# A change to a kernel

A Trainium2 kernel in Tile for eight cores. Each change is traced through the code before it is run; then its result is given, and at the end why.

## The inputs

From the reference program:

~~~python
kernel_name = 'mk_adaln_d1_jaxref_r4_a8c630'
_drawn_inputs = setup_float32
def setup_float32(seed: int=0):
    np.random.seed(seed)
    _w = jnp.asarray
    def _L0_attn_setup():
        import jax, jax.numpy as jnp
        import numpy as np
        B, S, DIM = (2, 512, 256)
        H, DH = (16, 64)
        WIN = 128
        key = jax.random.key(0)
        k1, k2, k3 = jax.random.split(key, 3)
        x = jax.random.normal(k1, (B, S, DIM), dtype=jnp.float32)
        Wqkv = jax.random.normal(k2, (DIM, 3 * H * DH), dtype=jnp.float32) * DIM ** (-0.5)
        Wout = jax.random.normal(k3, (H * DH, DIM), dtype=jnp.float32) * (H * DH) ** (-0.5)
        return {'x': x, 'Wqkv': Wqkv, 'Wout': Wout}
    _L0_attn_in = _L0_attn_setup()
    def _L0_ffn_setup():
        import math
        import jax, jax.numpy as jnp
        import numpy as np
        B, L, D, FF, E, K = (4, 512, 256, 1024, 8, 2)
        CAPACITY_FACTOR = 1.25
        T = B * L
        CAP = math.ceil(CAPACITY_FACTOR * T * K / E)
        key = jax.random.key(0)
        ks = jax.random.split(key, 7)
        return {'h': jax.random.normal(ks[0], (B, L, D), dtype=jnp.float32), 'gate_w': 0.02 * jax.random.normal(ks[1], (E, D), dtype=jnp.float32), 'gate_b': jnp.zeros((E,), dtype=jnp.float32), 'W1': 0.02 * jax.random.normal(ks[2], (E, D, FF), dtype=jnp.float32), 'b1': jnp.zeros((E, FF), dtype=jnp.float32), 'W2': 0.02 * jax.random.normal(ks[3], (E, FF, D), dtype=jnp.float32), 'b2': jnp.zeros((E, D), dtype=jnp.float32)}
    _L0_ffn_in = _L0_ffn_setup()
    _L0_c = _w((lambda *s: np.random.randn(*s).astype(np.float32) * 0.05)(2, 256))
    _L0_wmod = _w((lambda *s: np.random.randn(*s).astype(np.float32) * 0.05)(256, 6 * 256) * 256 ** (-0.5))
    _d = {'L0_attn_x': _L0_attn_in['x'], 'L0_attn_Wqkv': _L0_attn_in['Wqkv'], 'L0_attn_Wout': _L0_attn_in['Wout'], 'L0_ffn_gate_w': _L0_ffn_in['gate_w'], 'L0_ffn_gate_b': _L0_ffn_in['gate_b'], 'L0_ffn_W1': _L0_ffn_in['W1'], 'L0_ffn_b1': _L0_ffn_in['b1'], 'L0_ffn_W2': _L0_ffn_in['W2'], 'L0_ffn_b2': _L0_ffn_in['b2'], 'L0_c': _L0_c, 'L0_wmod': _L0_wmod}
    _x0 = _d['L0_attn_x']
    _d['L0_attn_x'] = jax.random.normal(jax.random.fold_in(jax.random.key(0), 1), (2, 2048, 256), dtype=_x0.dtype)
    del _x0
    return _d
def setup_float32(seed=0):
    import zlib
    import numpy as np
    out = dict(_drawn_inputs(seed))
    spreads = {'L0_ffn_gate_b': (0.0, 0.8), 'L0_ffn_b1': (0.0, 0.8), 'L0_ffn_b2': (0.0, 0.8)}
    factors = {'L0_ffn_gate_w': 5.811, 'L0_ffn_W1': 7.522, 'L0_ffn_W2': 6.024}
    for name, (base, spread) in spreads.items():
        noise = np.random.default_rng([zlib.crc32(name.encode()), seed]).standard_normal(out[name].shape)
        drawn = base * np.exp(spread * noise) if base else spread * noise
        out[name] = jnp.asarray(drawn.astype(out[name].dtype))
    for name, factor in factors.items():
        out[name] = (out[name] * factor).astype(out[name].dtype)
    return out
def setup_inputs():
    return {k: jnp.asarray(v).astype(jnp.bfloat16) for k, v in setup_float32(0).items()}
~~~

## The kernel

This version passes the check below. Parts that the changes do not touch are left out, as marked.

~~~python
from contextlib import ExitStack
import concourse.bass as bass
import concourse.tile as tile
from concourse import mybir
BF = mybir.dt.bfloat16
HF = mybir.dt.float16
F32 = mybir.dt.float32
U32 = mybir.dt.uint32
I32 = mybir.dt.int32
ACTF = mybir.ActivationFunctionType
ALU = mybir.AluOpType
AX = mybir.AxisListType
ENG = mybir.EngineType
# ... lines 14 to 19 left out
def kernel(tc, ins, outs):
# ... lines 21 to 24 left out
    W1, b1, W2, b2 = ins["L0_ffn_W1"], ins["L0_ffn_b1"], ins["L0_ffn_W2"], ins["L0_ffn_b2"]
# ... lines 26 to 30 left out
    with tc.sbuf_pool(name="const", bufs=1) as cp, tc.sbuf_pool(name="work", bufs=2) as wp, \
            ExitStack() as es:
        pools = {}
        def open_psum(**tags):
            if pools:
                pools["es"].close()
            pools["es"] = es.enter_context(ExitStack())
            pools["p"] = pools["es"].enter_context(tc.psum_pool(name="ps%d" % len(tags), bufs=1))
            pools["b"] = tags
        def psum(tag, shape, dt, name):
            return pools["p"].tile(shape, dt, name=name, tag=tag, bufs=pools["b"][tag])
        def ta():
            return "a" if "a" in pools["b"] else "x"
        open_psum(s=2, a=3, acc=1)
        nc.scalar.preload_act_table_set("natural_log_exp_and_others")
        x_sb = cp.tile([128, 5, 256], BF, name="x_sb")
        hs = ((q_s * 4 + 15) % 16) * 128
        nc.sync.dma_start(out=x_sb[:, 1:5, :], in_=x[0, bass.ds(q_s * 512, 512), :].rearrange("(n p) d -> p n d", p=128))
        nc.sync.dma_start(out=x_sb[:, 0, :], in_=x[0, bass.ds(hs, 128), :])
        cT = cp.tile([128, 2], BF, name="cT")
        nc.scalar.dma_start(out=cT[:], in_=c[0, :].rearrange("(k p) -> p k", p=128))
        wmod_sb = cp.tile([128, 2, 1536], BF, name="wmod_sb")
        wmod_r = wmod[:, :].rearrange("(k p) e -> p k e", p=128)
        nc.scalar.dma_start(out=wmod_sb[:, :, 0:512], in_=wmod_r[:, :, 0:512])
        wqkv_sb = cp.tile([128, 2, 3072], BF, name="wqkv_sb")
        for j in (2, 1, 0):
            nc.sync.dma_start(out=wqkv_sb[:, :, j * 1024:(j + 1) * 1024],
                              in_=Wqkv[:, j * 1024:(j + 1) * 1024].rearrange("(k p) e -> p k e", p=128))
        nc.sync.dma_start(out=wmod_sb[:, :, 512:1536], in_=wmod_r[:, :, 512:1536])
        wout_sb = cp.tile([128, 8, 256], BF, name="wout_sb")
        nc.sync.dma_start(out=wout_sb[:], in_=Wout[:, :].rearrange("(k p) e -> p k e", p=128))
        gw8 = cp.tile([8, 256], BF, name="gw8")
        nc.sync.dma_start(out=gw8[:], in_=gate_w[:, :])
        gbias = cp.tile([128, 8], BF, name="gbias")
# ... lines 65 to 72 stand in the diff
            nc.sync.dma_start(out=w1_sb[:, e], in_=W1[e].rearrange("(k p) f -> p k f", p=128))
            nc.sync.dma_start(out=w2_sb[:, e], in_=W2[e].rearrange("(k p) d -> p k d", p=128))
        ones_f = cp.tile([128, 128], F32, name="ones_f")
        nc.gpsimd.memset(ones_f[:], 1.0)
        ident = cp.tile([128, 128], F32, name="ident")
        nc.gpsimd.affine_select(out=ident[:], in_=ones_f[:], compare_op=ALU.is_equal, fill=0.0, base=0,
# ... lines 79 to 81 left out
        ident_b = cp.tile([128, 128], BF, name="ident_b")
        nc.vector.tensor_copy(ident_b[:], ident[:])
        ones_b = cp.tile([128, 128], BF, name="ones_b")
        nc.vector.memset(ones_b[:], 1.0)
        tri_b = cp.tile([128, 128], BF, name="tri_b")
        nc.gpsimd.affine_select(out=tri_b[:], in_=ones_b[:], compare_op=ALU.is_ge, fill=0.0, base=0,
                                pattern=[[1, 128]], channel_multiplier=-1)
        iota8 = cp.tile([128, 8], F32, name="iota8")
        nc.gpsimd.iota(iota8[:], pattern=[[1, 8]], base=0, channel_multiplier=0, allow_small_or_imprecise_dtypes=True)
        iotaS = cp.tile([128, 512], HF, name="iotaS")
        nc.gpsimd.iota(iotaS[:], pattern=[[1, 512]], base=0, channel_multiplier=0, allow_small_or_imprecise_dtypes=True)
        iota1 = cp.tile([128, 256], HF, name="iota1")
        nc.gpsimd.iota(iota1[:], pattern=[[1, 256]], base=1, channel_multiplier=0, allow_small_or_imprecise_dtypes=True)
# ... lines 95 to 119 left out
        scB = cp.tile([128, 2, 128], BF, name="scB")
        nc.vector.tensor_copy(scB[:], sc[:].unsqueeze(2).to_broadcast([128, 2, 128]))
        modT = cp.tile([128, 6, 2], F32, name="modT")
# ... lines 123 to 130 left out
        sa, sb = modT[:, 0, :], modT[:, 3, :]
        ca1 = cp.tile([128, 2], F32, name="ca1")
        cb1 = cp.tile([128, 2], F32, name="cb1")
        nc.vector.tensor_scalar(out=ca1[:], in0=modT[:, 1, :], scalar1=1.0, scalar2=None, op0=ALU.add)
        def gate(out_, in_, shape, name):
            sg = wp.tile(shape, F32, name="sg" + name, bufs=1)
            nc.vector.tensor_scalar(out=sg[:], in0=in_, scalar1=0.0, scalar2=None, op0=ALU.is_ge)
            nc.vector.tensor_scalar(out=sg[:], in0=sg[:], scalar1=2.0, scalar2=-1.0, op0=ALU.mult, op1=ALU.add)
            ab = wp.tile(shape, F32, name="ab" + name, bufs=1)
            nc.vector.tensor_tensor(out=ab[:], in0=in_, in1=sg[:], op=ALU.mult)
            nc.vector.tensor_scalar(out=ab[:], in0=ab[:], scalar1=0.25, scalar2=None, op0=ALU.max)
            nc.vector.tensor_tensor(out=out_, in0=ab[:], in1=sg[:], op=ALU.mult)
        def rows_gate(gi, name):
            gp = psum("a", [128, 512], F32, "gp")
            for k in range(2):
                nc.tensor.matmul(gp[:, 0:256], lhsT=scB[:, k, :], rhs=wmod_sb[:, k, gi * 256:(gi + 1) * 256],
                                 start=(k == 0), stop=(k == 1))
            g = cp.tile([128, 256], F32, name=name)
            gate(g[:], gp[:, 0:256], [128, 256], "r")
            return g
# ... lines 151 to 163 left out
        hT = cp.tile([128, 2, 640], HF, name="hT")
        for i in range(5):
            nc.vector.tensor_scalar(out=h_n[:, i, :], in0=x_sb[:, i, :], scalar1=mv1[:, i, 0:1], scalar2=rs1[:, i:i + 1],
                                    op0=ALU.subtract, op1=ALU.mult)
        for k in range(2):
            tp = psum("a", [128, 1024], HF, "tp")
            for i in range(5):
                nc.tensor.transpose(tp[:, i * 128:(i + 1) * 128], h_n[:, i, k * 128:(k + 1) * 128], ident_h[:])
            if k == 0:
                nc.scalar.activation(out=hT[:, k, :], in_=tp[:, 0:640], func=ACTF.Identity, scale=ca1[:, k:k + 1],
                                     bias=sa[:, k:k + 1])
            else:
                nc.vector.tensor_scalar(out=hT[:, k, :], in0=tp[:, 0:640], scalar1=ca1[:, k:k + 1], scalar2=sa[:, k:k + 1],
                                        op0=ALU.mult, op1=ALU.add)
        qT = cp.tile([128, 8, 512], HF, name="qT", tag="kq")
        kT = cp.tile([128, 8, 640], HF, name="kT")
        v_sb = cp.tile([128, 5, 16, 65], HF, name="v_sb")
        nc.gpsimd.memset(v_sb[:, :, :, 64:65], 1.0)
        nc.gpsimd.tensor_scalar(out=v_sb[:, 0, :, 64:65], in0=v_sb[:, 0, :, 64:65], scalar1=flag[:, 0:1], scalar2=None,
                                op0=ALU.mult)
        def v_half(j, hf):
            ps = psum("a", [128, 512], F32, "vps")
            for k in range(2):
                nc.tensor.matmul(ps[:], lhsT=hT[:, k, j * 128:(j + 1) * 128],
                                 rhs=wqkv_sb[:, k, 2048 + hf * 512:2048 + (hf + 1) * 512], start=(k == 0), stop=(k == 1))
            dst = v_sb[:, j, hf * 8:hf * 8 + 8, 0:64]
            src = ps[:].rearrange("p (h d) -> p h d", d=64)
            if j == 0:
                nc.vector.tensor_scalar(out=dst, in0=src, scalar1=flag[:, 0:1], scalar2=None, op0=ALU.mult)
            elif hf == 0:
# ... lines 194 to 218 stand in the diff
            sgn = 1 if b == 0 else -1
            nc.gpsimd.affine_select(out=msk[:, b, :], in_=ones_f[:], compare_op=ALU.is_ge, fill=0.0,
                                    base=(-1 if b == 0 else 0), pattern=[[-sgn, 128]], channel_multiplier=sgn)
        def attn_scores(hf, p):
            ps = psum("s", [128, 2, 512], F32, "sps")
            for (j, i0, i1, s0) in ((0, 0, 1, 0), (1, 0, 2, 1), (2, 1, 2, 3)):
                for h in range(2):
                    r = slice(h * 64, h * 64 + 64)
                    nc.tensor.matmul(ps[:, h, s0 * 128:(s0 + i1 - i0) * 128],
                                     lhsT=kT[r, p, (2 * hf + j) * 128:(2 * hf + j + 1) * 128],
                                     rhs=qT[r, p, (2 * hf + i0) * 128:(2 * hf + i1) * 128], start=True, stop=True)
            pt = wp.tile([128, 2, 2, 2, 128], HF, name="pt", bufs=4)
            nc.scalar.activation(out=pt[:].rearrange("p a b c d -> p a (b c d)"), in_=ps[:], func=ACTF.Exp, scale=0.125)
            for b in range(2):
                sgn = 1 if b == 0 else -1
                if b == 1 and hf == 1 and p % 2 == 0:
                    m = msk[:, b, :].unsqueeze(1).unsqueeze(1).to_broadcast([128, 2, 2, 128])
                    nc.vector.tensor_tensor(out=pt[:, :, :, b, :], in0=pt[:, :, :, b, :], in1=m, op=ALU.mult)
                else:
                    nc.gpsimd.affine_select(out=pt[:, :, :, b, :], in_=pt[:, :, :, b, :], compare_op=ALU.is_ge, fill=0.0,
                                            base=(-1 if b == 0 else 0), pattern=[[0, 2], [0, 2], [-sgn, 128]],
                                            channel_multiplier=sgn)
            return pt
        def attn_av(hf, p, pt):
            ops = psum("a", [128, 2, 2, 65], F32, "ops")
# ... lines 244 to 248 left out
            rec = rec_all[:, hf, p].unsqueeze(3)
            nc.vector.reciprocal(out=rec, in_=ops[:, :, :, 64:65])
            o = wp.tile([128, 2, 128], HF, name="o", bufs=4)
            nc.vector.tensor_tensor(out=o[:].rearrange("q i (h d) -> q i h d", d=64),
                                    in0=ops[:, :, :, 0:64], in1=rec.to_broadcast([128, 2, 2, 64]), op=ALU.mult)
            return o
        def attn_tr(hf, p, o):
            tp = psum("a", [128, 256], HF, "otp")
            for i in range(2):
                nc.tensor.transpose(tp[:, i * 128:(i + 1) * 128], o[:, i, :], ident_h[:])
            oT = wp.tile([128, 256], HF, name="oT", bufs=4)
            if p % 2 == 0:
                nc.scalar.copy(out=oT[:], in_=tp[:])
# ... lines 262 to 264 left out
        def attn_proj(p, oT, acc):
            for i in range(2):
                nc.tensor.matmul(acc[:, i, :], lhsT=oT[:, i * 128:(i + 1) * 128], rhs=woutg[:, p, :],
                                 start=(p == 0 and i == 0), stop=(p == 7 and i == 1), skip_group_check=True)
# ... lines 269 to 278 stand in the diff
            sbB = wp.tile([128, 2, 128], F32, name="sbB", bufs=1)
            for k in range(2):
                nc.tensor.transpose(ps[:, k * 8:(k + 1) * 8], gw8[:, k * 128:(k + 1) * 128], ident_b[0:8, 0:8])
            nc.vector.tensor_copy(gwTf[:].rearrange("p a b -> p (a b)"), ps[:, 0:16])
            for k in range(2):
                nc.vector.tensor_scalar(out=gwm[:, k, :], in0=gwTf[:, k, :], scalar1=cb1[:, k:k + 1], scalar2=None, op0=ALU.mult)
            nc.vector.tensor_copy(sbB[:], sb.unsqueeze(2).to_broadcast([128, 2, 128]))
            ps2 = psum("a", [128, 512], F32, "cstp")
            for k in range(2):
                nc.tensor.matmul(ps2[:, 0:8], lhsT=sbB[:, k, :], rhs=gwTf[:, k, :], start=(k == 0), stop=(k == 1))
# ... lines 289 to 299 stand in the diff
        lg = cp.tile([128, 4, 8], F32, name="lg")
        def post_x1(hf, acc):
            nc.vector.tensor_tensor(out=x1[:, 2 * hf:2 * hf + 2, :], in0=acc[:], in1=x_sb[:, 1 + 2 * hf:3 + 2 * hf, :], op=ALU.add)
        def post_ln(hf):
            st = wp.tile([128, 2, 6], F32, name="st")
            mv = wp.tile([128, 2, 2], F32, name="mv")
            for i in range(2):
                nc.vector.bn_stats(out=st[:, i, :], in_=x1[:, 2 * hf + i, :])
            for i in range(2):
                nc.vector.bn_aggr(out=mv[:, i, :], in_=st[:, i, :])
            rs2 = rstd(mv[:, :, 1], 2, "rs2")
# ... lines 311 to 317 stand in the diff
                for k in range(2):
                    nc.tensor.transpose(tq[:, (2 * i + k) * 128:(2 * i + k + 1) * 128], h2n[:, 2 * hf + i, k * 128:(k + 1) * 128], ident[:])
            h2T = wp.tile([128, 512], F32, name="h2T", bufs=1)
            nc.scalar.copy(out=h2T[:], in_=tq[:])
            return h2T
        def post_logits(hf, h2T):
            lp = psum(ta(), [128, 512], F32, "lp")
            for i in range(2):
                for k in range(2):
                    nc.tensor.matmul(lp[:, i * 8:i * 8 + 8], lhsT=h2T[:, (2 * i + k) * 128:(2 * i + k + 1) * 128], rhs=gwm[:, k, :],
                                     start=(k == 0), stop=(k == 1))
            nc.vector.tensor_tensor(out=lg[:, 2 * hf:2 * hf + 2, :], in0=lp[:, 0:16].rearrange("p (i e) -> p i e", i=2),
                                    in1=cstB[:].unsqueeze(1).to_broadcast([128, 2, 8]), op=ALU.add)
        m8 = cp.tile([128, 4, 8], F32, name="m8")
        ix = cp.tile([128, 4, 8], U32, name="ix")
        oh = cp.tile([128, 4, 3, 8], BF, name="oh")
        slot = cp.tile([128, 4, 2], F32, name="slot")
        prb = cp.tile([128, 4, 2], F32, name="prb")
        cum = cp.tile([128, 4, 24], F32, name="cum")
        cnt = cp.tile([128, 2, 24], F32, name="cnt")
        nb = [cp.tile([128, 2, 8], I32, name="nb%d" % h) for h in range(2)]
        def routing(hf):
            bl = slice(2 * hf, 2 * hf + 2)
            for i in range(2 * hf, 2 * hf + 2):
                nc.vector.max(out=m8[:, i, :], in_=lg[:, i, :])
                nc.vector.max_index(out=ix[:, i, :], in_max=m8[:, i, :], in_values=lg[:, i, :])
            nc.vector.tensor_tensor(out=oh[:, bl, 0:2, :], in0=ix[:, bl, 0:2].unsqueeze(3).to_broadcast([128, 2, 2, 8]),
                                    in1=iota8[:].unsqueeze(1).unsqueeze(1).to_broadcast([128, 2, 2, 8]), op=ALU.is_equal)
            nc.vector.tensor_tensor(out=oh[:, bl, 2, :], in0=oh[:, bl, 0, :], in1=oh[:, bl, 1, :], op=ALU.add)
            ps = psum(ta(), [128, 512], F32, "cps")
            f = lambda i: oh[:, 2 * hf + i].rearrange("p c e -> p (c e)")
            nc.tensor.matmul(ps[:, 48:72], lhsT=ones_b[:], rhs=f(0), start=True, stop=False)
            nc.tensor.matmul(ps[:, 48:72], lhsT=ones_b[:], rhs=f(1), start=False, stop=True)
            nc.tensor.matmul(ps[:, 0:24], lhsT=tri_b[:], rhs=f(0), start=True, stop=True)
            nc.tensor.matmul(ps[:, 24:48], lhsT=ones_b[:], rhs=f(0), start=True, stop=False)
            nc.tensor.matmul(ps[:, 24:48], lhsT=tri_b[:], rhs=f(1), start=False, stop=True)
            nc.vector.tensor_copy(cnt[:, hf, :], ps[:, 48:72])
            nc.vector.tensor_copy(cum[:, bl, :], ps[:, 0:48].rearrange("p (i f) -> p i f", i=2))
            n_e = cnt[:, hf, 16:24]
            inc = wp.tile([128, 8], F32, name="inc")
            zero8 = wp.tile([128, 8], F32, name="zero8")
            nc.vector.memset(zero8[:], 0.0)
            nc.vector.tensor_tensor_scan(out=inc[:], data0=n_e, data1=zero8[:], initial=0.0, op0=ALU.add, op1=ALU.add)
            nc.vector.tensor_tensor(out=inc[:], in0=inc[:], in1=n_e, op=ALU.subtract)
            nc.vector.tensor_scalar(out=nb[hf][:, 0, :], in0=n_e, scalar1=1.0, scalar2=None, op0=ALU.max)
            nc.vector.tensor_copy(nb[hf][:, 1, :], inc[:])
            sl = wp.tile([128, 2, 8], F32, name="sl")
            nc.vector.tensor_tensor(out=sl[:], in0=cum[:, bl, 16:24], in1=inc[:].unsqueeze(1).to_broadcast([128, 2, 8]), op=ALU.add)
            sl2 = wp.tile([128, 2, 2, 8], F32, name="sl2")
            nc.vector.tensor_tensor(out=sl2[:], in0=sl[:].unsqueeze(2).to_broadcast([128, 2, 2, 8]), in1=oh[:, bl, 0:2, :], op=ALU.mult)
            nc.vector.tensor_reduce(out=slot[:, bl, :], in_=sl2[:], op=ALU.add, axis=AX.X)
            nc.vector.tensor_scalar(out=slot[:, bl, :], in0=slot[:, bl, :], scalar1=-1.0, scalar2=None, op0=ALU.add)
        def probs(hf):
            bl = slice(2 * hf, 2 * hf + 2)
            ex = wp.tile([128, 2, 8], F32, name="ex")
            nc.vector.tensor_tensor(out=ex[:], in0=m8[:, bl, :], in1=m8[:, bl, 0:1].to_broadcast([128, 2, 8]), op=ALU.subtract)
            nc.scalar.activation(out=ex[:], in_=ex[:], func=ACTF.Exp)
            se = wp.tile([128, 2, 1], F32, name="se")
# ... lines 376 to 459 stand in the diff
            cnt2 = cp.tile([128, 16], F32, name="cnt2")
            nc.vector.tensor_tensor(out=cnt2[:], in0=cnt[:, 0, 0:16], in1=cnt[:, 1, 0:16], op=ALU.add)
            with tc.collective(replica_groups=[list(range(8))], shared_outs=[every[:]], sems=1) as cc:
# ... lines 463 to 468 stand in the diff
                                    in1=ltm[:].unsqueeze(1).to_broadcast([128, 16, 8]), op=ALU.mult)
            nc.vector.tensor_reduce(out=base[:], in_=ev2[:], op=ALU.add, axis=AX.X)
            base1 = cp.tile([128, 16], F32, name="base1")
            nc.vector.tensor_tensor(out=base1[:], in0=base[:], in1=cnt[:, 0, 0:16], op=ALU.add)
            pos = cp.tile([128, 4, 16], F32, name="pos")
            for hf, b in ((0, base), (1, base1)):
                bl = slice(2 * hf, 2 * hf + 2)
                nc.vector.tensor_tensor(out=pos[:, bl, :], in0=cum[:, bl, 0:16], in1=b[:].unsqueeze(1).to_broadcast([128, 2, 16]), op=ALU.add)
            nc.vector.tensor_scalar(out=pos[:], in0=pos[:], scalar1=CAP, scalar2=None, op0=ALU.is_le)
# ... lines 478 to 485 stand in the diff
            for i in range(2):
                b = 2 * hf + i
# ... lines 488 to 503 stand in the diff
                yt = psum("x", [128, 2, 256], BF, "ytp")
# ... lines 505 to 520 stand in the diff
        def send(hf, res):
            fin = cp.tile([128, 8, 512], BF, name="fin%d" % hf, tag="wqkv_sb" if hf == 0 else "kq")
            with tc.collective(replica_groups=[list(range(8))], shared_outs=[fin[:]], sems=1) as cc:
                (recv,) = cc.sems
                inc = cc.remote_dma_broadcast_einops(fin[:], res[:].rearrange("p i d -> p (i d)"), remote_sem=recv, repeat="R p f -> S p R f")
                cc.wait_inc(recv, inc, acquire=[fin[:]])
            for i in range(2):
                (nc.sync if i == 0 else nc.scalar).dma_start(out=of[:, :, 2 * hf + i, :], in_=fin[:, :, i * 256:(i + 1) * 256])
# ... lines 529 to 542 stand in the diff
            if 0 <= u < N:
                os_[u] = attn_av(*seq[u], pts.pop(u))
            u = t - 3
            if 0 <= u < N:
                oTs[u] = attn_tr(*seq[u], os_.pop(u))
            u = t - 4
            if 0 <= u < N:
                hf, p = seq[u]
                if p == 0:
                    accs[hf] = psum("acc", [128, 2, 256], F32, "acc")
                attn_proj(p, oTs.pop(u), accs[hf])
# ... lines 554 to 562 stand in the diff
                    nc.vector.tensor_scalar(out=cb1[:], in0=modT[:, 4, :], scalar1=1.0, scalar2=None, op0=ALU.add)
                    ga_b = rows_gate(2, "ga_b")
# ... lines 565 to 599 stand in the diff
~~~

## The check

Each version is built for the chip and then run in the instruction-level simulator with its race detector on. The run must end, and the outputs must be finite and agree with the reference within bounds. A version can fail by a data race, a semaphore race, a deadlock, NaN or inf, wrong values, a read of memory that it has not written, or a refusal by the build. The simulator fills memory that was never written with NaN and refuses most reads of bytes that still belong to an earlier tile. Tile gives a tile its slot at its first write; tiles of one tag take their slots in the order in which the code first writes them, while other ready work may be reordered; a deadlock over slots is found when the kernel is built.

## Change 1, to the kernel above

~~~diff
--- before.py
+++ after.py
@@ -65,8 +65,8 @@
         nc.sync.dma_start(out=gbias[:], in_=gate_b[:].rearrange("(o e) -> o e", o=1).to_broadcast([128, 8]))
         b1n = cp.tile([64, 128], BF, name="b1n")
         nc.sync.dma_start(out=b1n[:], in_=b1[:, :].rearrange("e (f p) -> (e f) p", p=128))
-        b2n = cp.tile([16, 128], BF, name="b2n")
-        nc.sync.dma_start(out=b2n[:], in_=b2[:, :].rearrange("e (k p) -> (e k) p", p=128))
+        b2n = cp.tile([8, 256], BF, name="b2n")
+        nc.sync.dma_start(out=b2n[:], in_=b2[:, :])
         w1_sb = cp.tile([128, 8, 2, 1024], BF, name="w1_sb")
         w2_sb = cp.tile([128, 8, 8, 256], BF, name="w2_sb")
         for e in range(8):
@@ -194,25 +194,19 @@
                 nc.vector.tensor_copy(dst, src)
             else:
                 nc.scalar.copy(out=dst, in_=src)
-        def k_halo(g):
-            ps = psum("a", [128, 512], F32, "khps")
-            for p4 in range(4):
-                p = g * 4 + p4
-                for k in range(2):
-                    nc.tensor.matmul(ps[:, p4 * 128:(p4 + 1) * 128], lhsT=wqkv_sb[:, k, 1024 + p * 128:1024 + (p + 1) * 128],
-                                     rhs=hT[:, k, 0:128], start=(k == 0), stop=(k == 1))
-            nc.vector.tensor_copy(kT[:, g * 4:g * 4 + 4, 0:128], ps[:].rearrange("p (a b) -> p a b", a=4))
-        def qk_pair(p):
+        def qk_pair(hf, p):
+            q0 = 256 * hf
             ps = psum("a", [128, 512], F32, "qps")
             for k in range(2):
-                nc.tensor.matmul(ps[:], lhsT=wqkv_sb[:, k, p * 128:(p + 1) * 128], rhs=hT[:, k, 128:640],
+                nc.tensor.matmul(ps[:, 0:256], lhsT=wqkv_sb[:, k, p * 128:(p + 1) * 128], rhs=hT[:, k, 128 + q0:384 + q0],
                                  start=(k == 0), stop=(k == 1))
-            nc.scalar.copy(out=qT[:, p, :], in_=ps[:])
+            nc.scalar.copy(out=qT[:, p, q0:q0 + 256], in_=ps[:, 0:256])
+            k0, k1 = (0, 384) if hf == 0 else (384, 640)
             ps = psum("a", [128, 512], F32, "kps")
             for k in range(2):
-                nc.tensor.matmul(ps[:], lhsT=wqkv_sb[:, k, 1024 + p * 128:1024 + (p + 1) * 128], rhs=hT[:, k, 128:640],
+                nc.tensor.matmul(ps[:, 0:k1 - k0], lhsT=wqkv_sb[:, k, 1024 + p * 128:1024 + (p + 1) * 128], rhs=hT[:, k, k0:k1],
                                  start=(k == 0), stop=(k == 1))
-            nc.vector.tensor_copy(kT[:, p, 128:640], ps[:])
+            nc.vector.tensor_copy(kT[:, p, k0:k1], ps[:, 0:k1 - k0])
         rec_all = cp.tile([128, 2, 8, 2, 2], F32, name="rec_all")
         msk = cp.tile([128, 2, 128], HF, name="msk")
         for b in range(2):
@@ -269,10 +263,21 @@
         gwm = cp.tile([128, 2, 8], F32, name="gwm")
         cstB = cp.tile([128, 8], F32, name="cstB")
         b1f = cp.tile([128, 8, 8], F32, name="b1f")
-        b2f = cp.tile([128, 8, 2], F32, name="b2f")
-        gbT = cp.tile([128, 2], F32, name="gbT")
-        b2g = cp.tile([128, 8, 2], F32, name="b2g")
+        b2g = cp.tile([8, 256], BF, name="b2g")
         woutg = cp.tile([128, 8, 256], HF, name="woutg")
+        cbR = cp.tile([128, 256], F32, name="cbR")
+        sbR = cp.tile([128, 256], F32, name="sbR")
+        def prep_rows():
+            gp = psum("a", [128, 512], F32, "gp")
+            for j, gi in enumerate((4, 3)):
+                for k in range(2):
+                    nc.tensor.matmul(gp[:, j * 256:j * 256 + 256], lhsT=scB[:, k, :], rhs=wmod_sb[:, k, gi * 256:(gi + 1) * 256],
+                                     start=(k == 0), stop=(k == 1))
+            nc.vector.tensor_scalar(out=cbR[:], in0=gp[:, 0:256], scalar1=1.0, scalar2=None, op0=ALU.add)
+            nc.vector.tensor_copy(sbR[:], gp[:, 256:512])
+            gb = rows_gate(5, "gb_b")
+            nc.vector.tensor_tensor(out=b2g[:], in0=b2n[:], in1=gb[0:8, :], op=ALU.mult)
+            return gb
         def prep_gate():
             ps = psum("a", [128, 512], BF, "gwp")
             gwTf = wp.tile([128, 2, 8], F32, name="gwTf", bufs=1)
@@ -289,11 +294,7 @@
             nc.vector.tensor_tensor(out=cstB[:], in0=ps2[:, 0:8], in1=gbias[:], op=ALU.add)
             ps3 = psum("a", [128, 512], BF, "bp")
             nc.tensor.transpose(ps3[:, 0:64], b1n[:], ident_b[0:64, 0:64])
-            nc.tensor.transpose(ps3[:, 64:80], b2n[:], ident_b[0:16, 0:16])
             nc.vector.tensor_copy(b1f[:].rearrange("p a b -> p (a b)"), ps3[:, 0:64])
-            nc.vector.tensor_copy(b2f[:].rearrange("p a b -> p (a b)"), ps3[:, 64:80])
-            gate(gbT[:], modT[:, 5, :], [128, 2], "t")
-            nc.vector.tensor_tensor(out=b2g[:], in0=b2f[:], in1=gbT[:].unsqueeze(1).to_broadcast([128, 8, 2]), op=ALU.mult)
         x1 = cp.tile([128, 4, 256], F32, name="x1")
         h2n = cp.tile([128, 4, 256], F32, name="h2n")
         h2b = cp.tile([128, 4, 256], BF, name="h2b")
@@ -311,7 +312,10 @@
             for i in range(2):
                 nc.vector.tensor_scalar(out=h2n[:, 2 * hf + i, :], in0=x1[:, 2 * hf + i, :], scalar1=mv[:, i, 0:1],
                                         scalar2=rs2[:, i:i + 1], op0=ALU.subtract, op1=ALU.mult)
-            nc.gpsimd.tensor_copy(h2b[:, 2 * hf:2 * hf + 2, :], h2n[:, 2 * hf:2 * hf + 2, :])
+            bl = slice(2 * hf, 2 * hf + 2)
+            hm_ = wp.tile([128, 2, 256], F32, name="hmod", bufs=1)
+            nc.gpsimd.tensor_tensor(out=hm_[:], in0=h2n[:, bl, :], in1=cbR[:].unsqueeze(1).to_broadcast([128, 2, 256]), op=ALU.mult)
+            nc.gpsimd.tensor_tensor(out=h2b[:, bl, :], in0=hm_[:], in1=sbR[:].unsqueeze(1).to_broadcast([128, 2, 256]), op=ALU.add)
         def post_tr(hf):
             tq = psum(ta(), [128, 512], F32, "tq")
             for i in range(2):
@@ -376,84 +380,107 @@
             nc.vector.tensor_reduce(out=se[:], in_=ex[:], op=ALU.add, axis=AX.X)
             nc.vector.reciprocal(out=se[:], in_=se[:])
             nc.vector.tensor_tensor(out=prb[:, bl, :], in0=ex[:, :, 0:2], in1=se[:].to_broadcast([128, 2, 2]), op=ALU.mult)
-        ybT = [[cp.tile([128, 768], BF, name="ybT%d%d" % (h, k)) for k in range(2)] for h in range(2)]
-        yps = {}
-        def ffn_psum():
-            open_psum(x=3, h=3, y0=1, y1=1)
-            for k in range(2):
-                yps[k] = psum("y%d" % k, [128, 256], F32, "y%d" % k)
-                nc.vector.memset(yps[k][:], 0.0)
-        def experts(hf):
-            posr = wp.tile([128, 2, 8], F32, name="posr")
-            nc.vector.tensor_tensor(out=posr[:], in0=cum[:, 2 * hf:2 * hf + 2, 16:24], in1=oh[:, 2 * hf:2 * hf + 2, 2, :], op=ALU.mult)
-            why = "the counts and bases of 256 tokens, clamped on DVE"
-            engs = {"pe": (nc.tensor, ENG.PE), "act": (nc.scalar, ENG.Activation), "dve": (nc.vector, ENG.DVE)}
-            ns = {key: nc.values_load_multi_w_load_instructions(nb[hf][0:1, 0, :], engines=[et], min_val=1, max_val=256,
+        ybT = [cp.tile([128, 2, 768], BF, name="ybT%d" % h) for h in range(2)]
+        ytiles = []
+        engs = {"pe": (nc.tensor, ENG.PE), "act": (nc.scalar, ENG.Activation), "dve": (nc.vector, ENG.DVE)}
+        one_i = cp.tile([1, 2], I32, name="one_i")
+        nc.vector.memset(one_i[:], 1)
+        nc.vector.memset(one_i[:, 1:2], 256)
+        why = "constants, or counts and bases of 256 tokens"
+        consts = {key: nc.values_load_multi_w_load_instructions(one_i[0:1, :], engines=[et], min_val=1, max_val=256,
                                                                 skip_runtime_bounds_check_because=why)[1]
                   for key, (_, et) in engs.items()}
-            _, bact = nc.values_load_multi_w_load_instructions(nb[hf][0:1, 1, :], engines=[ENG.Activation], min_val=0, max_val=512,
-                                                               skip_runtime_bounds_check_because=why)
-            shp = {key: {} for key in engs}
-            def shapes(e):
-                for key, (eng, _) in engs.items():
-                    shp[key][e] = eng.shape_register(hf * 8 + e)
-                    eng.move_shape([shp[key][e]], [[(1, ns[key][e])]])
-            def gather(e):
-                shapes(e)
-                spe, sact, sdve = shp["pe"][e], shp["act"][e], shp["dve"][e]
-                ohe = []
+        def ffn_psum():
+            open_psum(x=2, h=4, y0=1, y1=1)
+            for j in range(2):
+                y = psum("y%d" % j, [128, 2, 256], F32, "y%d" % j)
+                nc.vector.memset(y[:], 0.0)
+                ytiles.append(y)
+        class Experts:
+            def __init__(self, hf):
+                self.hf = hf
+                self.shp = {}
+                self.ohe, self.xg, self.hm = {}, {}, {}
+            def load(self):
+                hf = self.hf
+                self.posr = wp.tile([128, 2, 8], F32, name="posr")
+                nc.vector.tensor_tensor(out=self.posr[:], in0=cum[:, 2 * hf:2 * hf + 2, 16:24], in1=oh[:, 2 * hf:2 * hf + 2, 2, :], op=ALU.mult)
+                ld = lambda r, et, lo, hi: nc.values_load_multi_w_load_instructions(
+                    nb[hf][0:1, r, :], engines=[et], min_val=lo, max_val=hi, skip_runtime_bounds_check_because=why)[1]
+                self.ns = {key: ld(0, engs[key][1], 1, 256) for key in ("dve", "pe", "act")}
+                self.base = ld(1, ENG.Activation, 0, 512)
+            def pick(self, e):
+                for key in ("dve", "pe", "act"):
+                    eng = engs[key][0]
+                    one, step = consts[key]
+                    n = self.ns[key][e]
+                    r = (e % 4) * 2
+                    self.shp[key, e] = eng.shape_register(r)
+                    if key == "dve":
+                        self.shp["dve2", e] = eng.shape_register(r + 1)
+                        eng.move_shape([self.shp[key, e], self.shp["dve2", e]], [[(one, n)], [(step, 2), (one, n)]])
+                    else:
+                        eng.move_shape([self.shp[key, e]], [[(one, n)]])
+                sdve = self.shp["dve", e]
+                self.ohe[e] = []
                 for i in range(2):
                     o = wp.tile([128, 256], BF, name="ohe%d" % i, bufs=3)
                     nc.vector.tensor_scalar(out=o[:].shape_from_register(sdve), in0=iota1[:].shape_from_register(sdve),
-                                            scalar1=posr[:, i, e:e + 1], scalar2=None, op0=ALU.is_equal)
-                    ohe.append(o)
-                xg = []
+                                            scalar1=self.posr[:, i, e:e + 1], scalar2=None, op0=ALU.is_equal)
+                    self.ohe[e].append(o)
+            def gather(self, e):
+                hf, spe = self.hf, self.shp["pe", e]
+                ps = psum("x", [128, 2, 256], F32, "xps")
+                ohe = self.ohe.pop(e)
                 for k in range(2):
-                    ps = psum("x", [128, 256], F32, "xps")
                     for i in range(2):
-                        nc.tensor.matmul(ps[:].shape_from_register(spe), lhsT=h2b[:, 2 * hf + i, k * 128:(k + 1) * 128],
+                        nc.tensor.matmul(ps[:, k, :].shape_from_register(spe), lhsT=h2b[:, 2 * hf + i, k * 128:(k + 1) * 128],
                                          rhs=ohe[i][:].shape_from_register(spe), start=(i == 0), stop=(i == 1))
-                    xk = wp.tile([128, 256], BF, name="xg%d" % k, bufs=2)
-                    nc.vector.tensor_scalar(out=xk[:].shape_from_register(sdve), in0=ps[:].shape_from_register(sdve),
-                                            scalar1=cb1[:, k:k + 1], scalar2=sb[:, k:k + 1], op0=ALU.mult, op1=ALU.add)
-                    xg.append(xk)
-                return xg
-            def mm1(e, xg):
-                spe, sact, sdve = shp["pe"][e], shp["act"][e], shp["dve"][e]
-                hm = []
+                xg = wp.tile([128, 2, 256], BF, name="xg", bufs=3)
+                s2 = self.shp["dve2", e]
+                nc.vector.tensor_copy(xg[:].shape_from_register(s2), ps[:].shape_from_register(s2))
+                self.xg[e] = xg
+            def mm1(self, e):
+                spe, sact, sdve = self.shp["pe", e], self.shp["act", e], self.shp["dve", e]
+                xg = self.xg.pop(e)
+                self.hm[e] = []
                 for f in range(8):
                     o = psum("h", [128, 256], F32, "hps")
                     for k in range(2):
                         nc.tensor.matmul(o[:].shape_from_register(spe), lhsT=w1_sb[:, e, k, f * 128:(f + 1) * 128],
-                                         rhs=xg[k][:].shape_from_register(spe), start=(k == 0), stop=(k == 1))
+                                         rhs=xg[:, k, :].shape_from_register(spe), start=(k == 0), stop=(k == 1))
                     m = wp.tile([128, 256], BF, name="hm%d" % f, bufs=2)
-                    if f in (0, 3, 6):
+                    if f % 2 == 0:
                         nc.scalar.activation(out=m[:].shape_from_register(sact), in_=o[:].shape_from_register(sact),
                                              func=ACTF.Relu, bias=b1f[:, e, f:f + 1])
                     else:
                         nc.vector.tensor_scalar(out=m[:].shape_from_register(sdve), in0=o[:].shape_from_register(sdve),
                                                 scalar1=b1f[:, e, f:f + 1], scalar2=0.0, op0=ALU.add, op1=ALU.max)
-                    hm.append(m)
-                return hm
-            def mm2(e, hm):
-                spe = shp["pe"][e]
+                    self.hm[e].append(m)
+            def mm2(self, e):
+                spe = self.shp["pe", e]
+                hm = self.hm.pop(e)
+                y = ytiles[e % 2]
                 for k in range(2):
-                    yp = yps[k]
                     for f in range(8):
-                        nc.tensor.matmul(yp[:].shape_from_register(spe), lhsT=w2_sb[:, e, f, k * 128:(k + 1) * 128],
+                        nc.tensor.matmul(y[:, k, :].shape_from_register(spe), lhsT=w2_sb[:, e, f, k * 128:(k + 1) * 128],
                                          rhs=hm[f][:].shape_from_register(spe), start=(f == 0), stop=(f == 7))
-                    nc.scalar.activation(out=ybT[hf][k][:, bass.ds(bact[e], 256)], in_=yp[:], func=ACTF.Identity,
-                                         scale=gbT[:, k:k + 1], bias=b2g[:, e, k:k + 1])
-            xg = gather(0)
-            hm_prev = None
-            for e in range(8):
-                nxt = gather(e + 1) if e < 7 else None
-                hm = mm1(e, xg)
-                if hm_prev is not None:
-                    mm2(e - 1, hm_prev)
-                xg, hm_prev = nxt, hm
-                yield
-            mm2(7, hm_prev)
+                nc.scalar.copy(out=ybT[self.hf][:, :, bass.ds(self.base[e], 256)], in_=y[:])
+            def start(self):
+                self.load()
+                self.pick(0)
+                self.pick(1)
+                self.gather(0)
+            def step(self, e):
+                if e + 2 < 8:
+                    self.pick(e + 2)
+                if e + 1 < 8:
+                    self.gather(e + 1)
+                self.mm1(e)
+                if e > 0:
+                    self.mm2(e - 1)
+            def finish(self):
+                self.mm2(7)
         every = cp.tile([128, 8, 16], F32, name="every")
         cw = cp.tile([128, 4, 2], F32, name="cw")
         def exchange_counts():
@@ -463,6 +490,8 @@
                 (recv,) = cc.sems
                 inc = cc.remote_dma_broadcast_einops(every[:], cnt2[:], remote_sem=recv, repeat="R p f -> S p R f")
                 cc.wait_inc(recv, inc, acquire=[every[:]])
+        wsum = cp.tile([128, 4, 8], BF, name="wsum")
+        def keep_weights():
             base = cp.tile([128, 16], F32, name="base")
             ev2 = cp.tile([128, 16, 8], F32, name="ev2")
             nc.vector.tensor_tensor(out=ev2[:], in0=every[:].rearrange("p r f -> p f r"),
@@ -478,8 +507,12 @@
             nc.vector.tensor_tensor(out=pos[:], in0=pos[:], in1=oh[:, :, 0:2, :].rearrange("p i c e -> p i (c e)"), op=ALU.mult)
             nc.vector.tensor_reduce(out=cw[:], in_=pos[:].rearrange("p i (c e) -> p i c e", c=2), op=ALU.add, axis=AX.X)
             nc.vector.tensor_tensor(out=cw[:], in0=cw[:], in1=prb[:], op=ALU.mult)
+            ws = wp.tile([128, 4, 2, 8], F32, name="ws", bufs=1)
+            nc.vector.tensor_tensor(out=ws[:], in0=oh[:, :, 0:2, :], in1=cw[:].unsqueeze(3).to_broadcast([128, 4, 2, 8]), op=ALU.mult)
+            nc.vector.tensor_tensor(out=wsum[:], in0=ws[:, :, 0, :], in1=ws[:, :, 1, :], op=ALU.add)
         res = cp.tile([128, 4, 256], BF, name="res")
         ohT = [cp.tile([128, 4, 256], BF, name="ohT%d" % h) for h in range(2)]
+        wsT = [cp.tile([8, 256], BF, name="wsT%d" % h) for h in range(2)]
         def weights(hf):
             ohs = wp.tile([128, 2, 512], BF, name="ohw", bufs=1)
             oht = wp.tile([128, 2, 512], BF, name="ohw2", bufs=1)
@@ -488,16 +521,19 @@
                 nc.vector.tensor_scalar(out=ohs[:, i, :], in0=iotaS[:], scalar1=slot[:, b, 0:1], scalar2=cw[:, b, 0:1], op0=ALU.is_equal, op1=ALU.mult)
                 nc.vector.tensor_scalar(out=oht[:, i, :], in0=iotaS[:], scalar1=slot[:, b, 1:2], scalar2=cw[:, b, 1:2], op0=ALU.is_equal, op1=ALU.mult)
                 nc.vector.tensor_tensor(out=ohs[:, i, :], in0=ohs[:, i, :], in1=oht[:, i, :], op=ALU.add)
+            return ohs
+        def weights_tr(hf, ohs):
             for j in range(2):
                 wps = psum("x", [128, 2, 256], BF, "wps")
                 for s in range(2):
                     for i in range(2):
                         q = 2 * j + s
                         nc.tensor.transpose(wps[:, s, i * 128:(i + 1) * 128], ohs[:, i, q * 128:(q + 1) * 128], ident_b[:])
-                if j == 0:
-                    nc.scalar.copy(out=ohT[hf][:, 0:2, :], in_=wps[:])
-                else:
-                    nc.vector.tensor_copy(ohT[hf][:, 2:4, :], wps[:])
+                nc.scalar.copy(out=ohT[hf][:, 2 * j:2 * j + 2, :], in_=wps[:])
+            wps = psum("x", [8, 256], BF, "wps8")
+            for i in range(2):
+                nc.tensor.transpose(wps[:, i * 128:(i + 1) * 128], wsum[:, 2 * hf + i, :], ident_b[:])
+            nc.vector.tensor_copy(wsT[hf][:], wps[:])
         def combine(hf):
             yb = wp.tile([128, 4, 256], BF, name="yb", bufs=1)
             for j in range(2):
@@ -505,16 +541,14 @@
                 for s in range(2):
                     for k in range(2):
                         q = 2 * j + s
-                        nc.tensor.transpose(yt[:, s, k * 128:(k + 1) * 128], ybT[hf][k][:, q * 128:(q + 1) * 128], ident_b[:])
-                if j == 0:
-                    nc.scalar.copy(out=yb[:, 0:2, :], in_=yt[:])
-                else:
-                    nc.vector.tensor_copy(yb[:, 2:4, :], yt[:])
+                        nc.tensor.transpose(yt[:, s, k * 128:(k + 1) * 128], ybT[hf][:, k, q * 128:(q + 1) * 128], ident_b[:])
+                nc.vector.tensor_tensor(out=yb[:, 2 * j:2 * j + 2, :], in0=yt[:], in1=gb_b[:].unsqueeze(1).to_broadcast([128, 2, 256]), op=ALU.mult)
             res = wp.tile([128, 2, 256], BF, name="res%d" % hf, bufs=1)
             for i in range(2):
-                ps = psum("x", [128, 256], F32, "fps")
+                ps = psum("h", [128, 256], F32, "fps")
+                nc.tensor.matmul(ps[:], lhsT=wsT[hf][:, i * 128:(i + 1) * 128], rhs=b2g[:], start=True, stop=False)
                 for s in range(4):
-                    nc.tensor.matmul(ps[:], lhsT=ohT[hf][:, s, i * 128:(i + 1) * 128], rhs=yb[:, s, :], start=(s == 0), stop=(s == 3))
+                    nc.tensor.matmul(ps[:], lhsT=ohT[hf][:, s, i * 128:(i + 1) * 128], rhs=yb[:, s, :], start=False, stop=(s == 3))
                 nc.vector.tensor_tensor(out=res[:, i, :], in0=ps[:], in1=x1[:, 2 * hf + i, :], op=ALU.add)
             return res
         of = out[:, :, :].rearrange("b s d -> (b s) d").rearrange("(r i p) d -> p r i d", r=8, p=128)
@@ -529,14 +563,12 @@
         for j in range(3):
             for h in range(2):
                 v_half(j, h)
-        for g in range(2):
-            k_halo(g)
         seq = [(hf, p) for hf in range(2) for p in range(8)]
         pts, os_, oTs, accs = {}, {}, {}, {}
         N = len(seq)
         def at(t):
-            if t + 1 < 8:
-                qk_pair(t + 1)
+            if t + 1 < N:
+                qk_pair(*seq[t + 1])
             if t < N:
                 pts[t] = attn_scores(*seq[t])
             u = t - 2
@@ -554,9 +586,9 @@
                 if p == 7:
                     post_x1(hf, accs[hf])
                     post_ln(hf)
-        h2T = None
+        ex0, ex1 = Experts(0), Experts(1)
         with tc.manual_schedule(engines={ENG.PE}):
-            qk_pair(0)
+            qk_pair(0, 0)
             for t in range(N + 4):
                 if t == 1:
                     mod_cols(4, 12)
@@ -565,35 +597,50 @@
                     for q in range(2):
                         nc.gpsimd.tensor_tensor(out=woutg[:, 4 * q:4 * q + 4, :], in0=wout_sb[:, 4 * q:4 * q + 4, :],
                                                 in1=ga_b[:].unsqueeze(1).to_broadcast([128, 4, 256]), op=ALU.mult)
-                if t == 3:
+                if t == 2:
                     prep_gate()
+                    gb_b = prep_rows()
                 if 4 <= t < 8:
                     v_half(3 + (t - 4) // 2, t % 2)
                 at(t)
+                if t == 13:
+                    h2T = post_tr(0)
                 if t == 14:
-                    h2T = post_tr(0)
-                if t == 16:
                     post_logits(0, h2T)
                     routing(0)
         ffn_psum()
-        g0 = experts(0)
-        next(g0)
-        h2T = post_tr(1)
-        next(g0)
-        post_logits(1, h2T)
-        routing(1)
-        probs(0)
-        probs(1)
-        exchange_counts()
-        for _ in g0:
-            pass
-        weights(0)
-        g1 = experts(1)
-        next(g1)
-        res0 = combine(0)
-        send(0, res0)
-        for j, _ in enumerate(g1):
-            if j == 2:
-                weights(1)
-        res1 = combine(1)
+        with tc.manual_schedule(engines={ENG.PE, ENG.DVE, ENG.Activation}):
+            ex0.start()
+            for e in range(8):
+                ex0.step(e)
+                if e == 0:
+                    h2T = post_tr(1)
+                if e == 1:
+                    post_logits(1, h2T)
+                    routing(1)
+                if e == 2:
+                    probs(0)
+                    probs(1)
+                    exchange_counts()
+            ex1.load()
+            ex0.finish()
+            ex1.pick(0)
+            ex1.pick(1)
+            ex1.gather(0)
+            for e in range(8):
+                ex1.step(e)
+                if e == 0:
+                    keep_weights()
+                    w0 = weights(0)
+                if e == 1:
+                    weights_tr(0, w0)
+                if e == 2:
+                    res0 = combine(0)
+                    send(0, res0)
+                if e == 3:
+                    w1 = weights(1)
+                if e == 4:
+                    weights_tr(1, w1)
+            ex1.finish()
+            res1 = combine(1)
         send(1, res1)
~~~

### Trace

1. Hunks in order.
 - `b2n` becomes `[8, 256]`, one plain DMA.
 - `k_halo` goes; `qk_pair(hf, p)` does half the queries and 384 or 256 keys, on tag "a".
 - `b2f`, `gbT` go; `b2g` is `[8, 256]` BF; `prep_rows` makes `cbR`, `sbR`, `gb_b`.
 - `post_ln` makes a modulated `h2b` on GpSimd through `hmod`.
 - `experts` becomes class `Experts`: shape registers `(e % 4) * 2` and +1, one `xps` and one `xg` per expert, y tiles by `e % 2`, tags x=2, h=4, y0, y1.
 - `keep_weights` splits off; `wsum`, `wsT` are new; `weights_tr` splits off; `combine` adds a K=8 matmul.
 - The loop runs PE, DVE and Activation in manual order.

2. Does every key column exist before it is read? `k0, k1 = (0, 384) if hf == 0 else (384, 640)`. Scores for hf=0 read `kT` blocks 0 to 2, columns 0..383. hf=1 reads blocks 2 to 4, columns 256..639, so 256..383 come from the hf=0 call of the same p. `qk_pair(0, 0)` precedes the loop, and `at(t)` issues `seq[t+1]` up to t=14, which is (1,7). Queries are `hT` columns 128+q0 to 384+q0, matching `qT` q0..q0+255. Values 3 and 4 arrive at t=4..7, while hf=1 AV begins at t=10. `ps[:, 0:256]` and `ps[:, 0:k1 - k0]` are exactly what the matmuls wrote. Covered.

3. Modulation rows. `enumerate((4, 3))` puts scale in `gp[:, 0:256]` and shift in 256:512; `cbR` adds 1.0. The old gather used `cb1` (modT 4, plus 1) and `sb` (modT 3), so the algebra agrees. The second column group's start clears written bits for the whole bank, but the first group is finished and the Trainium skill's PSUM page says bits, not data, are cleared. `prep_rows` is at t=2; `post_ln(0)` is at t=11. `cb1` is written at t=1, before `prep_gate` at t=2. GpSimd operands `h2n`, `cbR`, `hm_`, `sbR`, `h2b` all sit in SBUF, and each core reads its own partitions. Legal.

4. Bias path. Formerly each row was gb·y + gb·b2, then weighted. Now `yb` is y times `gb_b`, and `wsT.T @ b2g` adds the sum of weight·b2·gb. `wsum[t, e]` adds both choices' `cw` under their one-hot, after the capacity mask. `wsT` is `[8, 256]`, `b2g` is `[8, 256]`, both from partition 0; the output is `[128, 256]`. The transpose of `wsum[:, b, :]`, `[128, 8]`, lands in an `[8, 128]` BF region, the input dtype. The accumulation starts at the bias matmul and stops at s=3. Equal up to rounding.

5. Banks. First pool: `s` is two banks by 2, plus 3 and 1: eight. Second: 2+4+1+1, and `[128, 2, 256]` F32 is 2048 bytes, one bank: eight. In `gather`, k=0 ends before k=1 starts; in `mm2` likewise, and the bit clear harms no open group. They fit.

6. Can shape registers be overwritten early? pick(0)→0,1; pick(1)→2,3; step 0 picks 2→4,5; step 1 picks 3→6,7; step 2 picks 4→0,1, after `mm2(0)` in step 1 on PE and after the relus of expert 0 on ACT and DVE. Step e writes group (e+2)%4 while live groups are e-1, e and e+1: distinct. At the join, `ex0.finish` uses group 3; ex1 picks 0 and 1, then 2, and reaches 3 only in step 1. Manual order on all three engines keeps that sequence.

7. The two-dimensional shape `[(step, 2), (one, n)]` has step 256 in elements, right for both `xg` and `ps`, whose k stride is 256 elements. `one_i` holds 1 and 256, and the limits are 1..256. Whether `move_shape` takes a register step beside an immediate count cannot be read from the printed code; it stays unproved.

8. Does NaN enter through columns past n? `xg`, `hm` and `o` are written and read with the same n. `y[:]` is read in full by `nc.scalar.copy`, but `ffn_psum` memsets both y tiles, and later residue is finite. ACT writes `ybT[:, :, base:base+256]` with base ≤512 into 768. Counts of 256 tokens sum to 512, ascending writes overwrite each tail, and the last one reaches at least 512. `combine` reads 0..511. Closed by those bounds.

9. Slot cycles in manual order.
 - PE: gather(0), gather(1), mm1(0), tq, gather(2), mm1(1), mm2(0).
 - DVE: pick(0), pick(1), xg copy 0, pick(2), copy 1, odd relus.
 - Copy 1 waits for gather(1), which PE issues before mm1(0), so no wait points backward.
 - `ohe` has 3 slots: expert 3's pick needs gather(0) done, which is earlier.
 - `hm` has 2: mm1(2) needs mm2(0), in step 1. The y tile for expert 2 needs ACT's copy of expert 0, also in step 1.
 - h=4: f=4 waits for the first of the relus of f=0 to f=3 to free a slot; on each engine the relus follow in f order.
 - `weights_tr` takes three x tiles; the third waits for ACT's first copy, whose transposes precede. `ohw` has one slot: `weights(1)` at e=3 follows `weights_tr(0)` at e=1.
 No cycle appears.

10. Cross-core waits. `exchange_counts` reads only local `cnt`; `keep_weights` consumes `every` in ex1 step 0. `send(0)` puts an ACT DMA behind the receive, so ACT may stall there, but each core's broadcast depends on its own `combine(0)`, issued earlier. `fin0` takes the `wqkv_sb` slot, last read at t=14; `fin1` takes `qT`'s, last read at t=15. No circular wait.

11. Space, in bytes per partition.
 - Weights `w1`, `w2`: 65536. `wqkv`, `wmod`, `wout`, `woutg`: 26624. `x_sb`, `hT` and `h_n` (taken as HF): 7680. `qT`, `kT`, `v_sb`: 28832.
 - `x1`, `h2n`, `h2b`: 10240. `ybT`, `ohT`, `wsT`, `res`: 13312. Four row tiles: 4096.
 - Remaining constants: about 10250. Const total: about 166600.
 - Work: `pt` 8192, `o` and `oT` 4096, `hm` 8192, `ohe` and `xg` 6144, `ohw` pair 4096, `hmod` and `h2T` 4096, `yb` and results 4096, gate pair 2048, rest about 2700: about 43700.
 The sum is about 210300 against about 208 KiB (the Trainium skill's SBUF page gives 224 − 16 KiB). On the printed tiles it fits by roughly 2.5 KB. Left-out lines appear to hold only small tiles; this is the narrowest margin.

12. Registers. `ex1.load()` runs while `ex0.base[7]` is still wanted on ACT: 16 new, 2 constants and 1 old. The limit is not stated by the Trainium skill; the added pressure is small.

13. Weighing: no certain fault was found. The riskiest new access is the full-bank read of `y[:]`, closed by `nc.vector.memset(y[:], 0.0)`; shape-register reuse closes by the modulo-4 distance. What remains is a build refusal over space or over the register-valued step. The forecast is a pass.

Verdict before the run: it passes the check (chance of passing: 77 in 100).

### Result

The version passed the check.

## Why change 1 passed

A near version read memory that it had not written, or went out of bounds:

~~~text
concourse.bass_interp.WorkerFailure: Worker process crashed during simulation: 1 (exit code 1), 2 (exit code 1), 3 (exit code 1), 4 (exit code 1), 5 (exit code 1), 6 (exit code 1), 7 (exit code 1), 8 (exit code 1)
Worker 1 raised RuntimeError: Attempt to read data for sbuf tensor hm0_1257 (id: 156) accessed memory that's partially uninitialized
(The other workers' errors are in this exception's `raised`, and on stderr.)
~~~

From that version to this one:

~~~diff
--- before.py
+++ after.py
@@ -415,5 +415,5 @@
                     one, step = consts[key]
                     n = self.ns[key][e]
-                    r = (e % 3) * 2
+                    r = (e % 4) * 2
                     self.shp[key, e] = eng.shape_register(r)
                     if key == "dve":
~~~

The place most easily broken is the reuse of shape registers. `step(e)` calls `self.pick(e + 2)` before `self.mm2(e - 1)`, so the counts of experts e-1, e, e+1 and e+2 are in use across one step. With `r = (e % 4) * 2` these four take four different groups. Manual order on PE, DVE and Activation keeps the written sequence, so the group of e-2, whose `mm2` was issued in step e-1, is the one rewritten.

The near version differs only in `r = (e % 3) * 2`. There `pick(e + 2)` rewrites the group of e-1 while `mm2(e - 1)` still has to read `hm[f][:].shape_from_register(spe)`. `mm2` then streams as many columns as expert e+2 has. Where that count is larger, it reads past what the relu wrote in `hm`; the message names exactly that, `hm0_1257` "partially uninitialized". Which expert was first is not shown. On a chip (not run) the same instruction would likely read stale columns; a smaller count would leave columns of y stale.

The two runs bear out the rule: an access shaped from a register uses the value that the register holds when the instruction issues. Columns past n are otherwise harmless, since `nc.vector.memset(y[:], 0.0)` precedes the full copies and later `ybT` writes cover each tail below column 512, the part that `combine` reads.

The trace in hindsight. The forecast was right, and step 6 decided it: experts e-1 to e+2 occupy four distinct groups, the very property that the near version lacks. Step 7 left open whether `[(step, 2), (one, n)]` is accepted; the pass settles that for the build. The pass also settles the space doubt of step 11 and the register doubt of step 12. Step 11 rested partly on a guess: it takes `h_n` as HF and the left-out tiles as small, so its total of about 210300 bytes cannot be confirmed from the printed lines. Step 13 ranks the read of `y[:]` first, with register reuse beside it.

To carry over. When a software pipeline keeps per-item sizes in a rotating set of shape registers, count the items from the newest pick to the oldest pending user in issue order, and check that the rotation is at least that long.
